# A change to a kernel

A Trainium2 kernel in raw Bass. Each change is traced through the code before it is run; then its result is given, and at the end why.

## The inputs

From the reference program:

~~~python
kernel_name = 'mk_flamingo_gated_d4_seqx_r4_e1ae16'
~~~

The reference program's inputs, by name, type and shape:

~~~text
x: float32 [8, 256, 256]
ctx_1024: float32 [8, 77, 256]
mask_BxS2_bf1: bool [8, 77]
g_xattn: float32 [4]
g_ffn: float32 [4]
L0_xattn_fm_w: float32 [16, 16]
L0_xattn_fm_b: float32 [16]
L0_xattn_fc_w: float32 [256, 512]
L0_xattn_fc_b: float32 [256]
L0_ffn_weight: float32 [256, 256]
L1_xattn_Wq: float32 [256, 256]
L1_xattn_bq: float32 [256]
L1_xattn_Wk: float32 [256, 256]
L1_xattn_bk: float32 [256]
L1_xattn_Wv: float32 [256, 256]
L1_xattn_bv: float32 [256]
L1_ffn_W1: float32 [1024, 256]
L1_ffn_b1: float32 [1024]
L1_ffn_W2: float32 [256, 1024]
L1_ffn_b2: float32 [256]
L2_xattn_wq_w: float32 [256, 256]
L2_xattn_wq_b: float32 [256]
L2_xattn_wk_w: float32 [256, 256]
L2_xattn_wk_b: float32 [256]
L2_xattn_wv_w: float32 [256, 256]
L2_xattn_wv_b: float32 [256]
L2_xattn_wo_w: float32 [256, 256]
L2_xattn_wo_b: float32 [256]
L2_ffn_router_w: float32 [8, 256]
L2_ffn_w1: float32 [8, 256, 1024]
L2_ffn_w2: float32 [8, 1024, 256]
L3_xattn_W1: float32 [256, 256]
L3_xattn_b1: float32 [256]
L3_xattn_W2: float32 [256, 256]
L3_xattn_b2: float32 [256]
L3_xattn_gamma: float32 [256]
L3_xattn_beta: float32 [256]
L3_ffn_weights: float32 [256, 256]
L3_ffn_scale: float32 [256]
L3_ffn_bias: float32 [256]
~~~

## The kernel

This version passes the check below. Parts that the changes do not touch are left out, as marked.

~~~python
B, S, D = 8, 256, 256
P = 128
CH = D // P
TT = B * S // P
TB = S // P
KEYS = 77
NK = B * KEYS
HALF = NK // 2
HEADS = 16
HG = 4
GR = HEADS // HG
GK = HG * KEYS
# ... lines 13 to 18 left out
PAIRS = B // 2
ITEMS = 2 * GR
# ... lines 21 to 24 left out
def build(nc, a, out, phases=8):
# ... lines 26 to 34 left out
    with ctx:
# ... lines 36 to 47 left out
            def past(self, n):
                return n + (self.base + 1)
# ... lines 50 to 55 left out
        class Chain:
            def __init__(self, eng, s, base=0):
                self.eng, self.s, self.base, self.n = eng, s, base, 0
            def step(self, ins):
                self.n += 1
                ins.then_inc(self.s.sem, 1)
            def settle(self):
                self.eng.wait_ge(self.s.sem, self.s.past(self.base + self.n))
            def link(self, ins):
                self.step(ins)
                self.settle()
# ... lines 67 to 73 left out
        x = sb("x", [P, TT, D])
        xkeep = sb("xkeep", [P, TT, D])
# ... lines 76 to 145 left out
        cols = sb("cols", [P, 20])
# ... lines 147 to 180 left out
        topv = sb("topv", [P, TT, 2])
        topi = sb("topi", [P, TT, 2])
        lower = sb("lower", [P, P])
        iota = sb("iota", [P, P + 4 * TT + MT])
        rown = sb("rown", [P, MT], i32)
        dest = sb("dest", [P, MT], i32)
        gate2 = sb("gate2", [P, TT, 2])
# ... lines 188 to 193 left out
        got = experts[:, 0:2 * TT * D].rearrange("p (b k t d) -> p b k t d", b=B, k=2, t=TB)
# ... lines 195 to 199 left out
        spots = ptall[:, 0:2 * TT * MT].bitcast(bf16).rearrange("p (q i j) -> p q i j", i=2, j=MT)
        here = ptall[:, 2 * TT * MT:3 * TT * MT].bitcast(bf16).rearrange("p (q j) -> p q j", j=MT)
# ... lines 202 to 208 left out
        xs_d = nc.dram_tensor("expert_in", [TT * P, D], f32).ap()
        yt_d = nc.dram_tensor("token_out", [3 * B * S + MT * P, D], f32).ap()
        L = (0, 3, 4)
        SC = B * GR
# ... lines 213 to 226 left out
        stat = shared("stat", {0: B, 4: TT})
# ... lines 228 to 232 left out
        done = shared("done", {0: B, 3: TT, 4: TT})
        dve = shared("dve", {4: TT})
        prep_p = {n: counted(f"prep_p{n}") for n in (0,)}
        prep_a = {n: counted(f"prep_a{n}") for n in (0, 4)}
        prep_v = {n: counted(f"prep_v{n}") for n in (0, 1, 3, 4)}
# ... lines 238 to 246 left out
        v2_s = sem("v2_s")
        z2_s = sem("z2_s")
# ... lines 249 to 256 left out
        f_p = shared("f_p", {0: B, 4: TT})
# ... lines 258 to 262 left out
        lg_p = counted("lg_p")
# ... lines 264 to 297 left out
        c8, r8, n8, t8, k8, f8, xb7 = gm, gs, gqm, gf, gk, gq2, gbi
        bet7 = sem("bet7")
        d8 = sem("d8")
        g7 = sem("g7")
        xg7 = sem("xg7")
        bt7 = sem("bt7")
        fold7 = sem("fold7")
        w8p = sem("w8p")
        inv_d = sem("inv_d")
        rt_l = counted("rt_l")
        rt_m = counted("rt_m")
        rt_i = counted("rt_i")
        rt_c = counted("rt_c")
        block = ctx.enter_context(nc.Block())
        TERN = 16
        def rows2(b):
            return x[:, TB * b:TB * b + TB, :]
        def late(n):
            return E * EW + n * EW
        N4 = SC
# ... lines 318 to 324 stand in the diff
               for h in (1, 0, 0, 0)]
        def l5_cols(b):
            return bank(3)[:, 320 + TB * E * b:320 + TB * E * (b + 1)] if b < B // 2 else bank(3)[:, 0:TB * E]
        def top_kb(q, p):
            return kb[p] if q else kb_first[p]
        def top_wk(q, p, c):
            return wk[p][:, CH * (q % 2) + c, :] if q else wq[p][:, c, :]
        def flat(v):
            return v.rearrange("p t n -> p (t n)").rearrange("p (j k) -> p j k", k=KEYS)
        @block.sync
        def _(sp):
            xv = a["x"].rearrange("b (t p) d -> p (b t) d", p=P)
            sp.dma_start(ident[:, :], a["ident"]).then_inc(s_ctx, 16)
            sp.dma_start(ctxn[:, :, :], a["ctx"].rearrange("b k d -> k b d")).then_inc(s_ctx, 16)
            for dst, key in ((lower, "lower"), (iota, "iota"), (hsel, "hsel"), (cols, "cols")):
                sp.dma_start(dst[:, :], a[key]).then_inc(s_cst, 16)
            sp.dma_start(graw[:, :], a["g"].partition_broadcast(P)).then_inc(s_cst, 16)
            sp.dma_start(rows, a["rows"].partition_broadcast(KEYS)).then_inc(s_cst, 16)
            sp.dma_start(row0[:, :], a["row0"]).then_inc(s_cst, 16)
            sp.dma_start(fmw[:, :, :], a["fmw"]).then_inc(s_w[0], 16)
# ... lines 345 to 359 left out
            if phases >= 3:
                sp.wait_ge(f_p[0].sem, f_p[0].past(B))
                sp.dma_start(stage2.rearrange("p (c n) -> p c n", c=FF // P),
                             a["bw2"].rearrange("(c p) n -> p c n", p=P)).then_inc(s_bw2, 16)
            if phases >= 6:
# ... lines 365 to 370 left out
                sp.wait_ge(done[3].sem, done[3].past(TT))
                sp.wait_ge(sc_p[4].sem, sc_p[4].past(ITEMS))
# ... lines 373 to 381 left out
                sp.wait_ge(done[4].sem, done[4].past(TT))
# ... lines 383 to 407 left out
        def _(gp):
# ... lines 409 to 482 left out
            for h in range(2):
                nc.gpsimd.memset(pair2[:, :, :, h, :, 16 - 16 * h:32 - 16 * h].rearrange("p b c h e -> p (b c) h e"),
                                 0.0).then_inc(z2_s, 1)
            gp.wait_ge(s_setp.sem, s_setp.past(3))
            if phases >= 4:
# ... lines 488 to 517 left out
                def top_mask(i):
                    b, u = 2 * (i // ITEMS) + i % 2, i % 2
# ... lines 520 to 523 left out
                def top_shift(i):
# ... lines 525 to 529 left out
                    if i + 2 < N4:
                        top_pads(u)
                def top_keys(q, p, c):
                    if q:
                        gp.wait_ge(sc_p[4].sem, sc_p[4].past(ITEMS * q - 5 + 4 * c + p))
                    if q == 1 and c == 0:
                        gp.wait_ge(done[3].sem, done[3].past(TT))
# ... lines 537 to 546 left out
                def top_norm(i):
                    u = i % 2
                    gp.wait_ge(rc_s, i + 1)
                    pv = flat(pr[u])
                    nc.gpsimd.tensor_tensor(pv, pv, rden[u][:, :].unsqueeze(2).broadcast_to([P, TB * HG, KEYS]),
                                            ALU.mult).then_inc(nm_s, 1)
# ... lines 553 to 567 left out
                            gp.wait_ge(prep_a[4].sem, prep_a[4].past(4))
                        for p in range(2):
                            top_keys(0, p, k - 16)
                    if 0 <= k - 2 < B:
                        post_scale(k - 2, 1e-5, mv_a, rs_a, nm_a, acs, an, ar)
                    if 0 <= k - 6 < B:
                        mid_bias(k - 6)
                        mid_scales(k - 6)
                    if 0 <= k - 10 < B:
                        mid_hidden(k - 10, 0)
                gp.wait_ge(prep_v[4].sem, prep_v[4].past(5))
                top_mask(0)
                for k in range(N4 + 2):
                    if 1 <= k < N4 + 1:
                        top_shift(k - 1)
                    if k >= 2:
                        top_norm(k - 2)
                    q, j = k // ITEMS, k % ITEMS
                    if k + 1 < N4:
                        top_mask(k + 1)
# ... lines 588 to 594 stand in the diff
                    if k - 1 in l5_at:
                        l5_scale(l5_at[k - 1])
                    if k == N4:
                        l5_scale(B // 2)
            if phases >= 5:
                for b in range(B // 2 + 1, B):
                    l5_scale(b)
            if phases >= 6:
                gp.wait_ge(inv_h, 1)
                nc.gpsimd.tensor_tensor(spots[:, :, 1, :], here, iota[:, P + 2 * TT:P + 4 * TT].unsqueeze(2)
                                        .broadcast_to([P, 2 * TT, MT]), ALU.mult).then_inc(inv_q, 1)
                gp.wait_ge(s_kd, B * 16)
                gp.wait_ge(keep_s.sem, keep_s.past(B))
                gp.wait_ge(inv_s.sem, inv_s.past(1))
                for j in range(MT + 6):
                    if j < MT:
                        gp.wait_ge(m_xp.sem, m_xp.past(max(j - 2, 0)))
                        gp.indirect_dma_start(xsb[j % 3], None, xs_d,
                                              bass.IndirectOffsetOnAxis(ap=rown[:, j:j + 1], axis=0)
                                              ).then_inc(s_ld[j % 3], 16)
# ... lines 615 to 652 left out
        def _(ac):
# ... lines 654 to 665 left out
            for j in range(2 * GR):
                ac.wait_ge(prep_p[0].sem, prep_p[0].past(j + 1))
                nc.scalar.activation(kall[:, j // 2, (j % 2) * HALF:(j % 2 + 1) * HALF], bank(j)[:, 0:HALF], ACT.Exp,
                                     bias=cols[:, 0:1]).then_inc(prep_a[0].sem, 1)
# ... lines 670 to 686 left out
            def lx_features(b, r):
# ... lines 688 to 691 left out
                nc.scalar.activation(wk[p][:, :, :].rearrange("p (u r) s -> p u r s", r=2)[:, :, r, :],
                                     bank(2 + r).rearrange("p (u s) -> p u s", u=2), ACT.Exp, bias=cols[:, 0:1]
# ... lines 694 to 703 left out
            def lx_out(b, j):
                i = GR * b + j
                ac.wait_ge(pv_p[0].sem, pv_p[0].past(i + 1))
                if b >= 2:
                    ac.wait_ge(f_p[0].sem, f_p[0].past(b - 1))
# ... lines 709 to 765 left out
            def mid_queries(b):
# ... lines 767 to 770 left out
                for m in range(CH):
                    ins = nc.scalar.activation(wq[p][:, m, :], bank(1)[:, m * S:(m + 1) * S], ACT.Identity,
                                               bias=cols[:, 1 + m:2 + m])
# ... lines 774 to 819 left out
            def mid_keys1(j):
                ac.wait_ge(k1p, j + 1)
                nc.scalar.activation(key1[:, j // 2, (j % 2) * HALF:(j % 2 + 1) * HALF], bank(4)[:, 0:HALF],
                                     ACT.Identity, bias=cols[:, 3 + j // 2:4 + j // 2]).then_inc(k1s, 1)
            def mid_keys2(j):
                ac.wait_ge(k2p, j + 1)
                if j == 0:
                    ac.wait_ge(kb_s[0].sem, kb_s[0].past(B))
                nc.scalar.activation(k2[:, j // 2, (j % 2) * HALF:(j % 2 + 1) * HALF], bank(6)[:, 0:HALF],
                                     ACT.Identity, bias=cols[:, 7 + j // 2:8 + j // 2]).then_inc(prep_a[4].sem, 1)
            if phases >= 4:
                def top_norm(q, p):
                    ac.wait_ge(rstd[4].sem, rstd[4].past(2 * q + p + 1))
                    if q:
                        ac.wait_ge(xtp[4].sem, xtp[4].past(2 * q - 1 + p))
                    else:
                        ac.wait_ge(ft, B)
                    for t in range(TB):
                        ins = nc.scalar.activation(xn[p][:, t, :], x[:, 4 * q + 2 * p + t, :], ACT.Identity,
                                                   bias=nm_l[p][:, t:t + 1], scale=rs_l[p][:, t, :])
                    ins.then_inc(nrm[4].sem, 1)
                def l5_norm(b):
# ... lines 842 to 848 stand in the diff
                    if b >= 2:
                        ac.wait_ge(lg_p.sem, lg_p.past(b - 1))
                    copy(xnT[b % 2][:, :, :].rearrange("p c s -> p (c s)"), bank(2)).then_inc(xts[5].sem, 1)
                def l5_turned_half(b, k):
                    ac.wait_ge(xtp[5].sem, xtp[5].past(b + 1))
                    ac.wait_ge(pv_p[4].sem, pv_p[4].past(k - 2))
                    if b:
                        ac.wait_ge(lg_p.sem, lg_p.past(b))
                    for t in range(TB):
                        ins = copy(xT5[b][:, t, :, :].rearrange("p c s -> p (c s)"), bank(6 + t)[:, S:2 * S])
                    ins.then_inc(xts[5].sem, 1)
                def top_turned(q, sides=range(2)):
                    for p in sides:
                        ac.wait_ge(xtp[4].sem, xtp[4].past(2 * q + p + 1))
                        if q:
                            ac.wait_ge(q_p[4].sem, q_p[4].past(2 * q - 1 + p))
                        else:
                            ac.wait_ge(fm, B)
                        copy(xnT[p][:, :, :].rearrange("p c s -> p (c s)"), bank((4 if q else 2) + p)).then_inc(xts[4].sem, 1)
                def top_queries(q, p):
# ... lines 869 to 871 left out
                    elif q == 1:
                        ac.wait_ge(done[3].sem, done[3].past(TT))
                    elif q == 3 and p == 0:
                        ac.wait_ge(lg_p.sem, lg_p.past(1))
                    for m in range(CH):
                        src = bank((4 if q else 2) + p)[:, m * S:(m + 1) * S]
                        nc.scalar.activation(top_wk(q, p, m), src, ACT.Identity,
                                             bias=cols[:, 12 + m:13 + m], scale=-0.25).then_inc(q_s[4].sem, 1)
                def top_scores(i):
                    u = i % 2
                    ac.wait_ge(sc_p[4].sem, sc_p[4].past(i + 1))
                    if i < 2:
                        ac.wait_ge(ad, B)
                    if i >= 2:
                        ac.wait_ge(s_ab.sem, s_ab.past(i - 1))
                    nc.scalar.activation(topv8[u][:, :, 0:KEYS].rearrange("p (t h) k -> p t h k", t=TB),
                                         ps[u][:, :, 0:GK].rearrange("p t (h k) -> p t h k", h=HG),
                                         ACT.Copy).then_inc(sc_r[4].sem, 1)
                def top_abs(i):
                    u = i % 2
                    ac.wait_ge(sc_d.sem, sc_d.past(i + 1))
                    if i == 0:
                        ac.wait_ge(go, TT)
                    if i >= 2:
                        ac.wait_ge(pt_p[4].sem, pt_p[4].past(i - 1))
                    nc.scalar.activation(flat(pr[u]), topv8[u][:, :, 0:KEYS], ACT.Abs).then_inc(s_ab.sem, 1)
# ... lines 898 to 903 stand in the diff
                            ac.wait_ge(nm_s, i - 1)
                    for j in range(4 * half, 4 * half + 4):
                        row = flat(pr[u])[:, j, :]
                        ins = nc.scalar.activation(row, row, ACT.Exp, scale=mcol[:, b:b + 1], accum_out=ssum[u][:, j:j + 1])
                    if half:
                        ins.then_inc(ex_s[4].sem, 1)
                def top_turned_probs(i):
                    ac.wait_ge(pt_p[4].sem, pt_p[4].past(i + 1))
                    if i >= 2:
                        ac.wait_ge(pv_p[4].sem, pv_p[4].past(i - 1))
                    nc.scalar.activation(pt[i % 2][:, :].rearrange("p (u n) -> p u n", u=2), ps[2][0:KEYS, :, :],
                                         ACT.Copy).then_inc(pt_s[4].sem, 1)
                def top_out(i):
                    q, j, u = i // ITEMS, i % ITEMS, i % 2
                    ac.wait_ge(pv_p[4].sem, pv_p[4].past(i + 1))
                    if q >= 2:
                        ac.wait_ge(f_p[4].sem, f_p[4].past(4 * (q - 1)))
                    copy(oT[u][:, CH * (q % 2) + j // 4, :], bank(6 + u)[:, 0:S]).then_inc(oc_s, 1)
                for k in range(B + 12):
                    if k < 4:
# ... lines 924 to 940 left out
                    if 0 <= k - 6 < B:
                        mid_norm_g(k - 6)
                    if 0 <= k - 11 < B:
                        mid_magic(k - 11, 1)
                    if 0 <= k - 4 < B:
                        mid_exp(k - 4)
                    if 0 <= k - 10 < B:
                        mid_gelu(k - 10, 0)
                    if 0 <= k - 9 < B:
                        mid_turned_g(k - 9)
                    if 0 <= k - 2 < B:
                        mid_norm_a(k - 2)
                    if 0 <= k - 4 < B:
                        mid_probs(k - 4)
                    if 0 <= k - 11 < B:
                        mid_hidden_t(k - 11, 0)
                    if 0 <= k - 10 < B:
                        mid_gelu(k - 10, 1)
                    if k in (14, 15):
                        top_norm(0, k - 14)
# ... lines 961 to 967 stand in the diff
                        top_queries(0, 1)
                for k in range(N4 + 3):
                    if 1 <= k < N4 + 1:
                        top_abs(k - 1)
                    q, j = (k - 1) // ITEMS + 1, (k - 1) % ITEMS
                    if k >= 3 and (k - 3) // 2 % 2:
                        top_out(k - 3)
                    if k + 1 < N4:
                        top_scores(k + 1)
                    if 1 <= k < N4 + 1:
                        top_exp(k - 1, 0)
                    if k and q < PAIRS:
                        if j == 3:
                            top_turned(q)
                        if j in (4, 5):
                            top_queries(q, j - 4)
                    if k - 3 in l5_at:
                        l5_turned_half(l5_at[k - 3], k)
                    if 1 <= k < N4 + 1:
                        top_exp(k - 1, 1)
                    if 2 <= k < N4 + 2:
# ... lines 989 to 998 stand in the diff
                l5_turned(B - 1)
                ac.wait_ge(rt_v.sem, rt_v.past(2))
                nc.scalar.activation(gate2[:, :, 1], gate2[:, :, 0], ACT.Exp).then_inc(rt_a.sem, 1)
            if phases >= 6:
                ac.wait_ge(routed.sem, routed.past(1))
                def gelu(j):
                    ac.wait_ge(m_h.sem, m_h.past(j + 1))
                    if j >= 2:
                        ac.wait_ge(m_y.sem, m_y.past(j - 1))
                    nc.scalar.activation(hidT[j % 2].rearrange("p (v n) -> p v n", v=2), ps[j % 2][:, :, :],
                                         ACT.Gelu).then_inc(m_g.sem, 1)
                def result(j):
                    ac.wait_ge(m_y.sem, m_y.past(j + 1))
                    if j >= 3:
                        ac.wait_ge(s_st[j % 3], 16 * (j // 3))
                    copy(ysb[j % 3], bank(4)[:, 0:D]).then_inc(m_ys.sem, 1)
                for j in range(MT + 1):
                    if j < MT:
                        gelu(j)
# ... lines 1018 to 1020 left out
            def post_relu(b):
# ... lines 1022 to 1027 left out
                for m in range(CH):
                    ins = nc.scalar.activation(wk[p][:, m, :], bank(4)[:, m * S:(m + 1) * S], ACT.Relu,
                                               bias=cols[:, 9 + m:10 + m])
# ... lines 1031 to 1101 left out
        def _(ve):
# ... lines 1103 to 1109 left out
            nc.vector.tensor_tensor(cols[:, 0:1], cols[:, 0:1], cols[:, 15:16], ALU.mult).then_inc(s_set.sem, 1)
# ... lines 1111 to 1125 left out
            for b in range(B):
                ve.wait_ge(prep_p[0].sem, prep_p[0].past(8 + b + 1))
                nc.vector.tensor_copy(v0[:, b, :, :], bank(b)[0:KEYS, :].rearrange("p (h e) -> p h e", h=HEADS)
                                      ).then_inc(prep_v[0].sem, 1)
# ... lines 1130 to 1154 left out
            def lx_sum(b):
                ve.wait_ge(xb_s[0].sem, xb_s[0].past(b + 1))
                ve.wait_ge(f_p[0].sem, f_p[0].past(b + 1))
                nc.vector.scalar_tensor_tensor(rows2(b), bank(0).rearrange("p (t d) -> p t d", t=TB), gates[:, 0:1],
                                               rows2(b), ALU.mult, ALU.add).then_inc(done[0].sem, 1)
            def mid_signs():
                c1 = Chain(ve, prep_v[1])
# ... lines 1162 to 1168 left out
            c3 = Chain(ve, prep_v[3])
# ... lines 1170 to 1208 left out
            def mid_values2(b):
# ... lines 1210 to 1216 left out
                ins.then_inc(v2_s, 1)
            def mid_stats_f(b):
                ve.wait_ge(done[0].sem, done[0].past(b + 1))
# ... lines 1220 to 1286 left out
            def mid_sum_g(b, t):
# ... lines 1288 to 1290 left out
                nc.vector.scalar_tensor_tensor(row, bank(7)[:, 0:D], sm[:, t, 2, b:b + 1], row, ALU.mult, ALU.add
                                               ).then_inc(done[3].sem, 1)
# ... lines 1293 to 1311 left out
            if phases >= 4:
                def top_stats(q, sides=range(2)):
                    ve.wait_ge(done[3].sem, done[3].past(4 * q + 2 * sides[-1] + 2))
                    if q == 0:
                        ve.wait_ge(fr, B)
                    for p in sides:
                        for t in range(TB):
                            nc.vector.bn_stats(st[p][:, t, :], x[:, 4 * q + 2 * p + t, :]).then_inc(dve[4].sem, 1)
                    if q:
                        ve.wait_ge(rstd[4].sem, rstd[4].past(2 * q))
                    for p in sides:
                        for t in range(TB):
                            ve.wait_ge(dve[4].sem, dve[4].past(4 * q + 2 * p + t + 1))
                            nc.vector.bn_aggr(mv[p][:, t, :], st[p][:, t, :]).then_inc(stat[4].sem, 1)
# ... lines 1326 to 1328 left out
                def drop_least(i):
# ... lines 1330 to 1336 left out
                    for half in range(2):
                        for j in range(4 * half, 4 * half + 4):
                            ins = nc.vector.max(m8[u][:, j, :], d[j])
                        ins.then_inc(tk_r.sem, 1)
                    for half in range(2):
                        ve.wait_ge(tk_r.sem, tk_r.past(base + half + 1))
                        for j in range(4 * half, 4 * half + 4):
                            ins = nc.vector.match_replace(d[j], m8[u][:, j, :], d[j], -BIG)
                        ins.then_inc(tk_r.sem, 1)
                    for half in range(2):
                        ve.wait_ge(tk_r.sem, tk_r.past(base + half + 3))
                        for j in range(4 * half, 4 * half + 4):
                            ins = nc.vector.max(m8b[u][:, j, :], d[j])
                        ins.then_inc(tk_r.sem, 1)
                    for half in range(2):
                        ve.wait_ge(tk_r.sem, tk_r.past(base + half + 5))
                        for j in range(4 * half, 4 * half + 4):
                            ins = nc.vector.match_replace(d[j], m8b[u][:, j, :], d[j], -BIG)
                    ins.then_inc(tk_s.sem, 1)
                def top_last(p):
                    ve.wait_ge(f_p[4].sem, f_p[4].past(4 * (PAIRS - 1) + 2 * p + 2))
                    ve.wait_ge(xb_s[4].sem, xb_s[4].past(2 * (PAIRS - 1) + p + 1))
                    two = x[:, 4 * (PAIRS - 1) + 2 * p:4 * (PAIRS - 1) + 2 * p + 2, :]
                    nc.vector.scalar_tensor_tensor(two, bank(p).rearrange("p (t d) -> p t d", t=TB), gates[:, 2:3], two,
                                                   ALU.mult, ALU.add).then_inc(done[4].sem, 2)
                def l5_stats(b):
                    p = b % 2
                    ve.wait_ge(done[4].sem, done[4].past(TB * b + TB))
                    at = [own_v.mark(nc.vector.bn_stats(st_b[p][:, t, :], x[:, TB * b + t, :])) for t in range(TB)]
                    if b >= 2:
                        ve.wait_ge(rstd[5].sem, rstd[5].past(b - 1))
                    for t in range(TB):
                        ve.wait_ge(own_v.sem, at[t])
                        ins = nc.vector.bn_aggr(mv_b[p][:, t, :], st_b[p][:, t, :])
                    ins.then_inc(stat[5].sem, 1)
                def l5_take(b):
                    ve.wait_ge(lg_p.sem, lg_p.past(b + 1))
                    nc.vector.tensor_copy(lg[b % 2][:, :, :], l5_cols(b).rearrange("p (t e) -> p t e", t=TB)
                                          ).then_inc(rt_l.sem, 1)
                def l5_choose(b):
                    p = b % 2
                    ve.wait_ge(rt_l.sem, rt_l.past(b + 1))
                    for t in range(TB):
                        ins = nc.vector.max(m8[p][:, t, :], lg[p][:, t, :])
                    ins.then_inc(rt_m.sem, 1)
                    ve.wait_ge(rt_m.sem, rt_m.past(b + 1))
                    for t in range(TB):
                        ins = nc.vector.max_index(ix[p][:, t, :], m8[p][:, t, :], lg[p][:, t, :])
                    ins.then_inc(rt_i.sem, 1)
                def l5_keep(b):
                    p = b % 2
                    ve.wait_ge(rt_i.sem, rt_i.past(b + 1))
                    nc.vector.tensor_copy(topv[:, TB * b:TB * b + TB, :], m8[p][:, 0:2, 0:2]).then_inc(rt_c.sem, 1)
                    nc.vector.tensor_copy(topi[:, TB * b:TB * b + TB, :], ix[p][:, :, 0:2]).then_inc(rt_c.sem, 1)
                def l5_pick(b):
                    l5_take(b)
                    if b:
                        l5_keep(b - 1)
                    l5_choose(b)
                def top_residual(q, m, k):
                    ve.wait_ge(f_p[4].sem, f_p[4].past(4 * q + m + 1))
                    ve.wait_ge(xb_s[4].sem, xb_s[4].past(2 * q + m // 2 + 1))
# ... lines 1399 to 1412 stand in the diff
                    if 0 <= k - 2 < B:
                        mid_sum_f(k - 2)
                    if 0 <= k - 7 < B:
                        mid_most(k - 7)
                    if 1 <= k < 7:
                        mid_ternary(k)
                    if 0 <= k - 6 < B:
                        mid_sum_a(k - 6)
                    if 0 <= k - 5 < B:
                        mid_over(k - 5)
                    if 0 <= k - 11 < B:
                        mid_scaled(k - 11, 1)
# ... lines 1425 to 1430 stand in the diff
                        mid_stats_a(k - 2)
                    if 0 <= k - 8 < B:
                        mid_ints(k - 8)
                    if 0 <= k - 2 < 4:
                        mid_values1(k - 2)
                    if 0 <= k - 11 < B:
                        mid_largest(k - 11, 1)
                    if 0 <= k - 5 < B:
                        mid_values2(k - 5)
                    if k == B + 12:
                        drop_least(0)
                    if 0 <= k - 13 < B:
                        mid_sum_g(k - 13, 1)
                    if 0 <= k - 10 < B:
                        mid_scaled(k - 10, 0)
                    if 0 <= k - 4 < B:
                        mid_soft(k - 4)
                    if 0 <= k - 11 < B:
                        mid_hidden_ints(k - 11, 0)
                    if 0 <= k - 12 < B:
                        mid_sum_g(k - 12, 0)
# ... lines 1452 to 1477 stand in the diff
                    l5_stats(B - 2 + p)
            if phases >= 5:
                for b in range(B // 2, B):
                    l5_pick(b)
                l5_keep(B - 1)
                ve.wait_ge(rt_c.sem, rt_c.past(16))
                c5 = Chain(ve, rt_v)
                oh3 = oh.rearrange("p (q e) -> p q e", e=E)
                c5.link(nc.vector.tensor_tensor(oh3, iota[:, 0:E].unsqueeze(1).broadcast_to([P, 2 * TT, E]),
                                                topi[:, :, :].rearrange("p t k -> p (t k)").unsqueeze(2)
                                                .broadcast_to([P, 2 * TT, E]), ALU.is_equal))
                c5.link(nc.vector.tensor_tensor(gate2[:, :, 0], topv[:, :, 1], topv[:, :, 0], ALU.subtract))
                lead, own = 8 * 16, slice(8 * 16, 24 * 16)
                til, til2, til3, end = small[:, 0:12], small[:, 12:24], small[:, 24:36], small[:, 36:44]
                off, raw = small[:, 48:64], small[:, 64:80]
                where, tl, rr, pos = (small[:, 96 + 32 * k:128 + 32 * k] for k in range(4))
                one = small[:, 224:240]
                c5.step(nc.vector.memset(sum0[:, 0:lead], 0.0))
                c5.step(nc.vector.memset(sum1[:, 0:lead], 0.0))
                c5.step(nc.vector.memset(small[:, 0:36], 0.0))
# ... lines 1498 to 1517 left out
                c5.link(nc.vector.tensor_tensor(cumo.rearrange("p (t n) -> p t n", t=TT),
                                                cum.rearrange("p (t n) -> p t n", t=TT),
                                                off.unsqueeze(1).broadcast_to([P, TT, 16]), ALU.add))
# ... lines 1521 to 1526 left out
                nc.vector.tensor_tensor(here, iota[:, 0:MT].unsqueeze(1).broadcast_to([P, 2 * TT, MT]),
                                        rr.unsqueeze(2).broadcast_to([P, 2 * TT, MT]), ALU.is_equal).then_inc(inv_h, 1)
# ... lines 1529 to 1554 left out
                def tile_weights(j, v):
                    if j:
                        half = m_h if v == 0 else m_hh
                        ve.wait_ge(half.sem, half.past(j))
# ... lines 1559 to 1568 left out
                c5.link(nc.vector.tensor_tensor(v3, v2, iota[:, P + 4 * TT:P + 4 * TT + MT], ALU.mult))
# ... lines 1570 to 1605 left out
            nc.vector.tensor_tensor(cols[:, 9:11], cols[:, 9:11], bank(6)[:, 0:2], ALU.add).then_inc(fold7, 1)
            for c in range(CH):
                nc.vector.tensor_scalar(w3a[:, c, :], w3a[:, c, :], cols[:, 16 + c:17 + c], None, ALU.mult).then_inc(fold7, 1)
# ... lines 1609 to 1708 left out
        def _(pe):
# ... lines 1710 to 1737 left out
            def lx_flip(b):
# ... lines 1739 to 1741 left out
                else:
                    pe.wait_ge(prep_v[0].sem, prep_v[0].past(1))
                if b > 2:
                    pe.wait_ge(done[0].sem, done[0].past(b - 2))
                flip(bank(0), xna[b % 2]).then_inc(xtp[0].sem, 1)
            def lx_queries(b):
# ... lines 1748 to 1751 left out
                else:
                    pe.wait_ge(prep_v[0].sem, prep_v[0].past(8))
                for u in range(2):
                    for r in range(2):
                        half = slice(64 * r, 64 * r + 64)
                        ins = nc.tensor.matmul(bank(2 + r)[:, u * S:(u + 1) * S], fmw[half, r, :], xTa[p][half, u, :],
                                               start=True, stop=True)
                ins.then_inc(q_p[0].sem, 1)
            def lx_scores(b, j):
# ... lines 1761 to 1766 left out
                for t in range(TB):
                    for r in range(2):
                        half = slice(64 * r, 64 * r + 64)
                        ins = nc.tensor.matmul(bank(4 + r)[:, t * 2 * KEYS:(t + 1) * 2 * KEYS],
                                               wk[p][half, j, t * P:(t + 1) * P], kx[p][half, j, :], start=True, stop=True)
# ... lines 1772 to 1793 left out
            def lx_final(b):
                pe.wait_ge(ot_s[0].sem, ot_s[0].past(GR * (b + 1)))
                pe.wait_ge(xts[0].sem, xts[0].past(min(b + 3, B)))
                if b:
                    pe.wait_ge(done[0].sem, done[0].past(b))
# ... lines 1799 to 1804 left out
                ins.then_inc(f_p[0].sem, 1)
# ... lines 1806 to 1862 left out
            def mid_values2(b):
                if b:
                    pe.wait_ge(v2_s, b)
# ... lines 1866 to 1869 left out
            def mid_total(k):
                pe.wait_ge(prep_v[3].sem, prep_v[3].past(k + 1))
# ... lines 1872 to 1875 left out
            def mid_flip_f(b, k):
                pe.wait_ge(fn, b + 1)
                if b == 0:
                    pe.wait_ge(done[0].sem, done[0].past(B))
# ... lines 1880 to 1883 left out
            def mid_signs(b, k):
# ... lines 1885 to 1887 left out
                if b == 0:
                    pe.wait_ge(prep_v[1].sem, prep_v[1].past(2))
# ... lines 1890 to 1926 left out
            def mid_values(b):
# ... lines 1928 to 1930 left out
                else:
                    pe.wait_ge(v1s, 4)
                    pe.wait_ge(prep_v[3].sem, prep_v[3].past(4))
# ... lines 1934 to 1948 left out
            def mid_first(b, t):
# ... lines 1950 to 1953 left out
                else:
                    pe.wait_ge(k1s, 4)
                    pe.wait_ge(v1s, 4)
                    pe.wait_ge(prep_v[3].sem, prep_v[3].past(TERN))
# ... lines 1958 to 1973 left out
            def mid_second(b, t):
                i = TB * b + t
                pe.wait_ge(ghc, i + 1)
                if i:
                    pe.wait_ge(done[3].sem, done[3].past(i))
                else:
                    pe.wait_ge(v2_s, B)
# ... lines 1981 to 1986 left out
            if phases >= 4:
# ... lines 1988 to 2013 left out
                def l5_logits_half(b):
# ... lines 2015 to 2021 left out
                    ins.then_inc(lg_p.sem, 1)
                def top_scores(i):
                    q, j, u = i // ITEMS, i % ITEMS, i % 2
# ... lines 2025 to 2030 left out
                    if i - 3 in top_parts:
                        pe.wait_ge(done[4].sem, done[4].past(top_parts[i - 3] + 1))
# ... lines 2033 to 2042 left out
                def top_probs(i):
                    q, j = (i + 1) // ITEMS + 1, (i + 1) % ITEMS
                    pe.wait_ge(nm_s, i + 1)
                    pe.wait_ge(pt_s[4].sem, pt_s[4].past(i))
                    if q < PAIRS and j == 3:
                        pe.wait_ge(xts[4].sem, xts[4].past(2 * q + 2))
                    elif q < PAIRS and j in (4, 5):
# ... lines 2050 to 2056 left out
                def top_values(i):
                    q, j, u = i // ITEMS, i % ITEMS, i % 2
# ... lines 2059 to 2066 left out
                def l5_flip(b):
                    pe.wait_ge(keep_s.sem, keep_s.past(b + 1))
                    if b == B // 2:
                        pe.wait_ge(sc_r[4].sem, sc_r[4].past(N4))
                        pe.wait_ge(done[4].sem, done[4].past(4 * (PAIRS - 1)))
                    else:
                        pe.wait_ge(xts[5].sem, xts[5].past(b))
                    flip(bank(2), xkeep[:, TB * b:TB * b + TB, :]).then_inc(xtp[5].sem, 1)
                def l5_logits(b):
# ... lines 2076 to 2082 left out
                    ins.then_inc(lg_p.sem, 1)
                def top_final(q, m, k):
                    p, t = m // 2, m % 2
                    pe.wait_ge(oc_s, ITEMS // 2 * q + p + 3)
                    pe.wait_ge(sc_r[4].sem, sc_r[4].past(min(k + 2, N4)))
                    if q == PAIRS - 1:
                        pe.wait_ge(done[4].sem, done[4].past(4 * q))
                    for h in range(CH):
                        dst = ps[(k + 1) % 2][:, h, 512 - P:512]
                        if q == PAIRS - 1:
# ... lines 2093 to 2096 left out
                    ins.then_inc(f_p[4].sem, 1)
                for k in range(B + 13):
# ... lines 2099 to 2108 left out
                    if 0 <= k - 10 < B:
                        mid_flip_g(k - 10, k)
                    if 0 <= k - 1 < B:
                        mid_flip_f(k - 1, k)
                    if 0 <= k - 12 < B:
                        mid_flip_h(k - 12, 0)
                    if 0 <= k - 5 < B:
                        mid_flip_p(k - 5)
                    if 0 <= k - 2 < 4:
                        mid_values1(k - 2)
                    if 0 <= k - 4 < B:
                        mid_queries(k - 4, k)
                    if 0 <= k - 5 < B:
                        mid_values2(k - 5)
                    if 0 <= k - 13 < B:
                        mid_second(k - 13, 1)
                    if 0 <= k - 10 < B:
                        mid_first(k - 10, 0)
                    if 0 <= k - 1 < 2:
                        mid_total(k - 1)
# ... lines 2129 to 2135 stand in the diff
                        mid_flip_a(k - 3, k)
                    if 0 <= k - 4 < B:
                        mid_scores(k - 4)
                    if k in (15, 16):
                        top_turn(0, [k - 15])
# ... lines 2141 to 2156 stand in the diff
                    if 2 <= k < N4 + 2:
                        top_probs(k - 2)
                        if k - 2 in l5_at:
                            l5_flip_half(l5_at[k - 2], k)
# ... lines 2161 to 2166 stand in the diff
                        if j == 3:
                            top_turn(q + 1)
                        if j in (4, 5):
                            top_queries(q + 1, j - 4)
                    if k >= N4 + 2:
# ... lines 2172 to 2178 stand in the diff
                l5_logits(B - 1)
                pe.wait_ge(rt_v.sem, rt_v.past(1))
                nc.tensor.matmul(bank(1)[:, 0:256], ones[:, :], oh, start=True, stop=True).then_inc(rt_p.sem, 1)
                nc.tensor.matmul(bank(0)[:, 0:256], lower[:, :], oh, start=True, stop=True).then_inc(rt_p.sem, 1)
                pe.wait_ge(inv_q, 1)
                for k in range(4):
                    pe.wait_ge(inv_v.sem, inv_v.past(k + 1))
                    for v in range(8):
                        ins = nc.tensor.matmul(bank(2)[:, 0:2 * MT], onehot[k % 2][:, v, :],
                                               spots[:, 8 * k + v, :, :], start=k == 0 and v == 0,
                                               stop=k == 3 and v == 7)
                    ins.then_inc(inv_p.sem, 1)
            if phases >= 6:
                pe.wait_ge(routed.sem, routed.past(1))
                pe.wait_ge(s_we, 2 * E * 16)
                def rows_t(j):
                    pe.wait_ge(s_ld[j % 3], 16 * (j // 3) + 16)
                    pe.wait_ge(m_xs.sem, m_xs.past(j))
                    for c in range(CH):
                        ins = nc.tensor.transpose(bank(5)[:, c * P:(c + 1) * P], xsb[j % 3][:, c * P:(c + 1) * P],
                                                  ident[:, :])
                    ins.then_inc(m_xp.sem, 1)
                def first(j):
# ... lines 2202 to 2204 left out
                    for v in (1, 0):
# ... lines 2206 to 2211 left out
                        half = m_hh if v else m_h
                        ins.then_inc(half.sem, 1)
# ... lines 2214 to 2232 left out
            for m in range(CH):
                for c in range(CH):
                    ins = nc.tensor.matmul(bank(6)[:, m:m + 1], w3a[:, c, m * P:(m + 1) * P], cols[:, 18 + c:19 + c],
# ... lines 2236 to 2329 left out
def kernel(**inputs):
# ... lines 2331 to 2342 left out
    cols = np.zeros((128, 20), np.float32)
    cols[:, 0] = np.tile(i["L0_xattn_fm_b"], 8)
    cols[:, 15] = np.where(p // 16 % 2 == 0, 1.0, -1.0)
    for n, key in ((1, "L1_xattn_bq"), (3, "L1_xattn_bk"), (5, "L2_xattn_wq_b"), (7, "L2_xattn_wk_b"), (9, "L3_xattn_b1"),
                   (16, "L3_xattn_gamma"), (18, "L3_xattn_beta")):
        cols[:, n:n + 2] = i[key].reshape(2, 128).T
# ... lines 2349 to 2356 left out
    given = {
# ... lines 2358 to 2363 left out
        "iota": iota, "hsel": hsel, "cols": cols,
# ... lines 2365 to 2390 left out
~~~

## The check

Each version is built for the chip and then run in the instruction-level simulator with its race detector on. The run must end, and the outputs must be finite and agree with the reference within bounds. A version can fail by a data race, a semaphore race, a deadlock, NaN or inf, wrong values, a read of memory that it has not written, or a refusal by the build. The simulator fills memory that was never written with NaN and refuses most reads of bytes that still belong to an earlier tile.

## Change 1, to the kernel above

~~~diff
--- before.py
+++ after.py
@@ -318,7 +318,8 @@
         val2 = vall[:, 0:B * HEADS * 32].rearrange("p (b h e) -> p b h e", b=B, h=HEADS)
         pair2 = vall[:, 0:B * HEADS * 32].rearrange("p (b c s h e) -> p b c s h e", b=B, c=CH, s=2, h=HG)
         k2 = kall[:, CH:2 * CH, :]
-        top_parts = {ITEMS * q + 10 + (0, 4, 5, 6)[m]: 4 * q + m for q in range(PAIRS - 1) for m in range(4)}
+        top_parts = {ITEMS * q + 10 + (m if q == PAIRS - 2 else (0, 4, 5, 6)[m]): 4 * q + m
+                     for q in range(PAIRS - 1) for m in range(4)}
         l5_at = {16: 0, 20: 1, 24: 2, 28: 3}
         l5_logit_at = {23: 0, 27: 1, 31: 2}
         xT5 = [wk[0][:, CH * h:CH * h + CH, :].rearrange("p c s -> p (c s)").rearrange("p (t c s) -> p t c s", t=TB, c=CH)
@@ -588,7 +589,7 @@
                     if k < N4 and j in (4, 5):
                         top_bias(q, j - 4)
                     if q + 1 < PAIRS:
-                        if j == 0:
+                        if j == (0 if q else 2):
                             top_scale(q + 1)
                         if j in (2, 3, 6, 7):
                             top_keys(q + 1, j % 2, j // 4)
@@ -842,7 +843,8 @@
                     p = b % 2
                     ac.wait_ge(rstd[5].sem, rstd[5].past(b + 1))
                     if b >= B // 2:
-                        ac.wait_ge(f_p[4].sem, f_p[4].past(TT - 2 if b < B - 2 else TT))
+                        last = 4 * (PAIRS - 2)
+                        ac.wait_ge(f_p[4].sem, f_p[4].past((last + 2, last + 6, last + 4, last + 8)[b - B // 2]))
                     post_norm(xkeep[:, TB * b:TB * b + TB, :], rows2(b), rs_b[p], nm_b[p]).then_inc(keep_s.sem, 1)
                 def l5_turned(b):
                     ac.wait_ge(xtp[5].sem, xtp[5].past(b + 1))
@@ -898,6 +900,8 @@
                 def top_exp(i, half):
                     u = i % 2
                     b = 2 * (i // ITEMS) + u
+                    if i == 0 and half == 0:
+                        ac.wait_ge(prep_v[4].sem, prep_v[4].past(5))
                     if half == 0:
                         ac.wait_ge(s_ab.sem, s_ab.past(i + 1))
                         if i >= 2:
@@ -961,7 +965,7 @@
                     if k in (16, 17):
                         top_turned(0, [k - 16])
                     if k == 18:
-                        ac.wait_ge(prep_v[4].sem, prep_v[4].past(5))
+                        ac.wait_ge(prep_v[4].sem, prep_v[4].past(1))
                         top_queries(0, 0)
                     if k == 19:
                         top_scores(0)
@@ -989,10 +993,12 @@
                         top_turned_probs(k - 2)
                     if k - 1 in l5_at:
                         l5_norm(l5_at[k - 1])
-                    if k // ITEMS + 1 < PAIRS and k % ITEMS in (1, 2):
-                        top_norm(k // ITEMS + 1, k % ITEMS - 1)
+                    if k == N4:
+                        l5_norm(B // 2)
+                    early = 1 if k >= ITEMS else 2
+                    if k // ITEMS + 1 < PAIRS and 0 <= k % ITEMS - early < 2:
+                        top_norm(k // ITEMS + 1, k % ITEMS - early)
             if phases >= 5:
-                l5_norm(B // 2)
                 for b in range(B // 2 + 1, B):
                     l5_norm(b)
                     l5_turned(b - 1)
@@ -1399,14 +1405,16 @@
                     src = ps[(k + 1) % 2][:, :, 512 - P:512]
                     row = x[:, 4 * q + m, :].rearrange("p (h n) -> p h n", h=CH)
                     nc.vector.scalar_tensor_tensor(row, src, gates[:, 2:3], row, ALU.mult, ALU.add).then_inc(done[4].sem, 1)
-                def top_masks():
+                def top_biases():
                     ve.wait_ge(s_w[4], 5 * 16)
                     c4 = Chain(ve, prep_v[4])
+                    c4.link(nc.vector.tensor_scalar(cols[:, 12:14], cols[:, 5:7], -0.25, None, ALU.mult))
+                def top_masks():
+                    c4 = Chain(ve, prep_v[4], 1)
                     c4.link(nc.vector.tensor_copy(mrow, mrow8[:, :]))
                     c4.link(nc.vector.tensor_reduce(mcol[:, :], mrow.rearrange("p (b k) -> p b k", b=B), AX.X, ALU.max))
                     c4.link(nc.vector.tensor_scalar(mcol[:, :], mcol[:, :], -1.0, None, ALU.mult))
                     c4.link(nc.vector.tensor_scalar(mrow, mrow, -BIG, BIG, ALU.mult, ALU.add))
-                    c4.link(nc.vector.tensor_scalar(cols[:, 12:14], cols[:, 5:7], -0.25, None, ALU.mult))
                 for k in range(B + 13):
                     if 1 <= k < B:
                         mid_stats_f(k)
@@ -1425,6 +1433,8 @@
                         mid_largest(k - 11, 0)
                     if 0 <= k - 12 < B:
                         mid_hidden_ints(k - 12, 1)
+                    if k == 19:
+                        top_masks()
                     if 0 <= k - 6 < B:
                         mid_stats_g(k - 6)
                     if 0 <= k - 2 < B:
@@ -1452,26 +1462,24 @@
                     if k in (13, 14):
                         top_stats(0, [k - 13])
                     if k == 17:
-                        top_masks()
-                top_stats(1)
+                        top_biases()
                 for k in range(N4 + 2):
                     if 1 <= k < N4:
                         drop_least(k)
                     elif k:
                         top_sums(k - 2)
+                    if k == 1:
+                        top_stats(1)
                     if k == N4:
-                        l5_stats(B // 2)
+                        for b in range(2):
+                            l5_stats(B // 2 + b)
                     if k % ITEMS == ITEMS - 1 and k // ITEMS + 2 < PAIRS:
                         top_stats(k // ITEMS + 2)
                     if k in top_parts:
                         top_residual(top_parts[k] // 4, top_parts[k] % 4, k)
                     if k in l5_at:
                         l5_stats(l5_at[k])
-                    if k == N4:
-                        for b in range(2):
-                            l5_pick(b)
-                l5_stats(B // 2 + 1)
-                for b in range(2, B // 2):
+                for b in range(B // 2):
                     l5_pick(b)
                 for p in range(2):
                     top_last(p)
@@ -2129,7 +2137,6 @@
                     if 0 <= k - 12 < B:
                         mid_flip_h(k - 12, 1)
                         if k == B + 11:
-                            pe.wait_ge(prep_v[4].sem, prep_v[4].past(5))
                             top_scores(0)
                         mid_second(k - 12, 0)
                     if 0 <= k - 3 < B:
@@ -2141,16 +2148,17 @@
                     if k in (17, 18):
                         top_queries(0, k - 17)
                 top_scores(1)
-                pe.wait_ge(done[3].sem, done[3].past(TT))
-                pe.wait_ge(v2_s, B)
-                pe.wait_ge(z2_s, 2)
                 for k in range(N4 + 4):
                     q, j = k // ITEMS, k % ITEMS
                     if k + 2 < N4:
                         top_scores(k + 2)
+                    if k == 2:
+                        pe.wait_ge(done[3].sem, done[3].past(TT))
+                        pe.wait_ge(v2_s, B)
+                        pe.wait_ge(z2_s, 2)
                     if k == N4:
                         pe.wait_ge(sc_r[4].sem, sc_r[4].past(N4))
-                        pe.wait_ge(done[4].sem, done[4].past(top_parts[k - 2] + 1))
+                        pe.wait_ge(done[4].sem, done[4].past(4 * (PAIRS - 1)))
                         l5_logits_half(B // 2 - 1)
                     if k in top_parts:
                         top_final(top_parts[k] // 4, top_parts[k] % 4, k)
@@ -2161,6 +2169,7 @@
                         if k - 3 in l5_at:
                             pe.wait_ge(xts[5].sem, xts[5].past(l5_at[k - 3] + 1))
                         if k == N4 + 1:
+                            l5_flip(B // 2)
                             top_final(PAIRS - 1, 0, k)
                         top_values(k - 2)
                     if q + 1 < PAIRS:
@@ -2172,7 +2181,6 @@
                         for m in range(1, 2) if k == N4 + 2 else range(2, 4):
                             top_final(PAIRS - 1, m, k)
             if phases >= 5:
-                l5_flip(B // 2)
                 for b in range(B // 2 + 1, B):
                     l5_flip(b)
                     l5_logits(b - 1)
~~~

### Trace

1. Diff inventory, in order.
   - `top_parts`: for q=2 the slots become 26, 27, 28, 29 instead of 26, 30, 31, 32.
   - GpSimd: `top_scale(1)` moves from k=0 to k=2.
   - `l5_norm`: the `f_p[4]` thresholds for b=4..7 become 10, 14, 12, 16 (formerly 14, 14, 16, 16), guarding writes of `xkeep`.
   - `top_exp(0, 0)`: new wait on `prep_v[4].past(5)`. ACT k==18 now waits only `past(1)`.
   - ACT main loop: `l5_norm(4)` moves into k=32, and `top_norm(1, p)` moves to k=2, 3.
   - VectorE: `top_biases` is split out at k=17 (`cols[:, 12:14]`), `top_masks` (`mrow`, `mcol`) moves to k=19, `top_stats(1)` to k=1, `l5_stats(5)` to k=32, and `l5_pick(0..3)` runs after the loop.
   - PE: the `prep_v[4]` wait before `top_scores(0)` is removed. The waits on `done[3]`, `v2_s` and `z2_s` move to k==2. The N4 wait becomes `done[4].past(12)`. `l5_flip(4)` (bank 2) moves to k=33.

2. Constants: GR=4, ITEMS=8, N4=32, PAIRS=4, TT=16, TB=2. E follows from `bank(1)[:, 0:256]` holding `oh` with 2*TT=32 groups, so E=8.

3. Does the split chain still count to 5? `top_biases` has base 0 and one link, so it waits `past(1)`. `top_masks` has `Chain(ve, prep_v[4], 1)`, and its four links wait `past(2)` to `past(5)`. The increments total 5, all from VectorE, and each link settles before the next, so its read-after-write steps are covered. The `s_w[4]` wait comes earlier on the same queue, at k=17, ahead of the read of `mrow8`.

4. Who reads the moved results? `top_queries(0, p)` on ACT takes `cols[:, 12:14]` and `past(1)` covers it. `mcol` is the `scale=` operand in `top_exp`, whose new wait for i==0 covers all later items. GpSimd still has `prep_v[4].past(5)` before `top_mask(0)`. The PE body of `top_scores` is partly unprinted. Its query operand is written by ACT after `past(1)`, posted at the same place in VectorE's k=17 trip, so the earlier VectorE progress is still implied through `q_s`. Whether PE reads `mrow` is not printed. The mask work sits on GpSimd.

5. Can `top_masks` at k=19 hang? It waits only on its own links. `drop_least(0)` is at VectorE k=20, later on the queue, so GpSimd's `past(5)` is met before VectorE depends on it.

6. PE waits moved to k==2. Issued ahead of them now are `top_scores(2)`, `(3)`, `(4)`. These write `ps[0]` and `ps[1]`, banks 0 to 3, which `top_scores(0)` and `(1)` already wrote before the old wait. Bank 7, read by `mid_sum_g`, is first touched by `top_values`, after the wait. `val2`, a view of the same bytes as `pair2`, is also an operand of the value step. `done[3]` reaches 16 through VectorE's k=20 trip, whose PE work was issued before this loop, so no cycle forms.

7. Stats, scale and norm of q=1.
   - VectorE k=1 runs `drop_least(1)` then `top_stats(1)`, whose `rstd[4].past(2)` is old work.
   - GpSimd k=2 runs `top_shift(1)`, `top_norm(0)` (which needs `rc_s` from VectorE k=2), `top_mask(3)`, then `top_scale(1)`.
   - ACT k=2 issues `top_scores(3)` before its `top_norm(1, 0)`, so `top_mask(3)` is fed.
   - ACT k=3 does `top_norm(1, 1)`. PE `top_turn(1)` at k=3 follows `top_probs(1)`, which ACT's k=3 trip needs. ACT `top_turned(1)` is at k=4.
   - At k=8 `early` is 1, giving k=9, 10 for q=2 with `top_scale(2)` at k=8, as before.

8. Parts of q=2.
   - `top_final(2,0,26)` waits `oc_s` >= 11. ACT outputs are i=2, 3, 6, 7 of each q, so 11 is `top_out(22)` at ACT k=25. For m=2, 12 is `top_out(23)` at ACT k=26, in time for PE k=28.
   - The destination at k=26 is `ps[1]`, and `sc_r.past(28)` says scores 27 were read. At k=29 it is `ps[0]` with `past(31)`.
   - Reuse: `top_scores(29)` has i-3=26 in `top_parts` and waits `done[4]` >= 9. Likewise 30 waits 10 and 31 waits 11. The residual of k=29 has no later score tile, and N4 waits 12.
   - Could the old lookup `top_parts[k - 2]` fail? Key 30 no longer exists, but that line was replaced by `4 * (PAIRS - 1)`.
   - Logit halves use bank 3 columns 320 to 383, clear of 384 to 511 and of scores 0 to 307.

9. `xkeep` thresholds. Are they too low? `oT[u]` has four chunks, indexed `CH * (q % 2) + j // 4`. Its placement is unprinted. The old pair 14/16 fits `oT[0]` over b=4, 5 and `oT[1]` over b=6, 7. Then b=4 is u=0, even q, last read by `top_final(2,1)`, count 10. b=5 is u=0, odd q: 14. b=6 is u=1, even q: 12. b=7: 16. All four match. `top_out(30)` and `(31)` write chunk 3 only, off the b=4 bytes.

10. `l5_norm(4)` at ACT k=32 needs `rstd[5]` 5 from GpSimd k=32. That needs `l5_stats(4)` at VectorE k=32, after `top_sums(30)`. `done[4]` 10 and 12 for b=4, 5 were issued by VectorE k=29. `rstd[5].past(4)` for b=5 is `l5_scale(3)`, at GpSimd k=29. The x rows are therefore ordered for ACT.

11. `l5_flip(4)` at PE k=33 waits `keep_s` 5 (ACT k=32), `sc_r` 32 and `done[4]` 12. Before it PE issued `top_probs(31)` and, at k=32, `top_values(30)`. ACT k=32 needs only PE `top_probs(30)`. Bank 2 has no remaining reader. `l5_turned(4)` still waits `xtp[5].past(5)`. `top_final(3,0)` then needs `oc_s` 15 from `top_out(30)` at ACT k=33, fed by k=32 values: no cycle.

12. Late picks. `l5_pick(0..3)` wait `lg_p` up to 4, posted at PE k=32, which waits on no pick in printed code. Picks keep order, so `rt_c` still reaches 16. `top_last(0)` then brings `done[4]` to 14 for `l5_stats(6)`, whose `rstd[5].past(5)` is met. The unprinted guard in `l5_logits(4)` on bank 3 is unchanged.

13. Weighing: no printed line gives a fault. The riskiest new access is the early `xkeep` write for b=4, closed by `f_p[4].past(last + 2)`. The remaining risk is in the unprinted aliases and in the PE body of `top_scores`. The forecast is a pass.

Verdict before the run: it passes the check (chance of passing: 86 in 100).

### Result

The version failed with a data race.

~~~text
PsumBankConflict: PSUM bank conflict (core 0): DVE READ(ps1) and the earlier PE WRITE(ps1) both use PSUM bank 3, partitions 0-31, and nothing orders them: the earlier instruction is PE instruction #1858 and engine DVE is only synchronized with PE instructions through #1850.
Prior Instruction I-11860 :  PE Matmult out=[dt.float32@ps1_set+888:[[1024, 128], [1, 8]]] in=[dt.float32@rwT_set+8:[[16, 128], [1, 8]], dt.float32@wk0_set+384:[[1024, 128], [1, 128]]] start_tensor_calc=False stop_tensor_calc=True tile_size=(128, 128) tile_position=(0, 0)  update:S[lg_p]++1
Current Instruction I-6395 : DVE TensorCopy wait:S[lg_p]>=2 out=[dt.float32@lg0_set:[[16, 128], [1, 16]]] in=[dt.float32@ps1_set+832:[[1024, 128], [1, 16]]]  update:S[rt_l]++1
~~~

## Trying a fix

The DVE read starts at `ps1` column 832, which is bank 3 column 320: `l5_take(0)`. The PE write at 888 is column 376 = 320 + 16*3 + 8, the second token tile of `l5_logits_half(3)`, issued at k == N4. The four halves share bank 3, but `l5_take(b)` waits only for `lg_p.past(b + 1)`, so batch 0's take may meet batch 3's write. Formerly part (2,3) sat at k=32: `top_final` followed the half on PE, and `top_residual` waited for its `f_p[4]` count before the picks. The new `top_parts` line puts it at 29, which dropped that order. A repair can make takes 0 to 3 wait for the fourth count. Raising the wait in `l5_take` covers all four and keeps the earlier slots.

~~~diff
--- before.py
+++ after.py
@@ -1377,5 +1377,5 @@
                     ins.then_inc(stat[5].sem, 1)
                 def l5_take(b):
-                    ve.wait_ge(lg_p.sem, lg_p.past(b + 1))
+                    ve.wait_ge(lg_p.sem, lg_p.past(max(b + 1, B // 2)))
                     nc.vector.tensor_copy(lg[b % 2][:, :, :], l5_cols(b).rearrange("p (t e) -> p t e", t=TB)
                                           ).then_inc(rt_l.sem, 1)
~~~

Takes 0 to 3 now wait for the fourth `lg_p` count, raised by the last matmul of `l5_logits_half(3)`; takes 4 to 7 keep their waits. PE reaches that half after `sc_r[4]` 32 and `done[4]` 12, both independent of the picks, so no cycle appears. The next writer of bank 3, `l5_logits(4)`, likely waits on `rt_l` in left-out lines. The main risk is another order that the moved `l5_flip(4)` or `l5_norm(4)` lost. A pass is likelier. Chance of passing: 82 in 100.

The patched version passed the check.

The pass confirms that ordering takes 0 to 3 after the fourth `lg_p` count removes the reported conflict; the patched version was not run on a chip. The wait cures the fault, and every part of the change stays. One wait before `for b in range(B // 2):` would also serve. The forecast's remark on `l5_logits(4)` is a guess at left-out lines.

## Why change 1 failed

Rule, from the message and the Trainium skill's PSUM page: two engines may not use one bank and quadrant together, even at disjoint columns. On a chip an overlap raises `PSUM_COLLISION` and readers mostly get wrong data. Whether the two accesses overlap in time there was not tried. Before the change, the residual of the last q=2 part stood ahead of the picks and protected them.

The trace in hindsight. Step 12 missed the fault: "`l5_pick(0..3)` wait `lg_p` up to 4" holds for the four picks together, but each waits only for its own count. The step tested for deadlock and for the `rt_c` count, and never asked what PE may be writing in the bank during the first read.

Step 8 helped to hide it. It called the logits "clear of 384 to 511 and of scores 0 to 307", a test by column where the unit is bank and quadrant. The same step recounted the q=2 parts but did not list what the old `top_residual` at k=32 had ordered.

The printed code was enough to see that the old order was lost: `l5_cols`, the place of `l5_logits_half(B // 2 - 1)` just before `if k in top_parts:`, and the new keys. That the left-out lines, those of `top_sums` among them, give no other order is shown by the message. Step 13's claim that no printed line gives a fault falls with it.

To carry over. When a change moves a step that carries a cross-engine wait to an earlier trip, list every later access which that wait also ordered. Check each PSUM access against every other engine's reads and writes in the same bank and quadrant, not only against the writer of the columns read.
